# A change to a kernel

A Trainium2 kernel in raw Bass for eight cores. Each change is traced through the code before it is run; then its result is given, and at the end why.

## The inputs

From the reference program:

~~~python
kernel_name = 'mk_conv_attn_hybrid_d2_conv_nhwc256_r4_cf2033'
~~~

The reference program's inputs, by name, type and shape, before any split over the cores:

~~~text
x: float32 [8, 56, 56, 64]
L0_conv_W: float32 [64, 64]
L1_attn_g_ffn1: float32 [64]
L1_attn_b_ffn1: float32 [64]
L1_attn_g_mhsa: float32 [64]
L1_attn_b_mhsa: float32 [64]
L1_attn_g_conv: float32 [64]
L1_attn_b_conv: float32 [64]
L1_attn_g_ffn2: float32 [64]
L1_attn_b_ffn2: float32 [64]
L1_attn_g_out: float32 [64]
L1_attn_b_out: float32 [64]
L1_attn_f1_ng: float32 [64]
L1_attn_f1_nb: float32 [64]
L1_attn_f1_w1: float32 [256, 64]
L1_attn_f1_b1: float32 [256]
L1_attn_f1_w2: float32 [64, 256]
L1_attn_f1_b2: float32 [64]
L1_attn_f2_ng: float32 [64]
L1_attn_f2_nb: float32 [64]
L1_attn_f2_w1: float32 [256, 64]
L1_attn_f2_b1: float32 [256]
L1_attn_f2_w2: float32 [64, 256]
L1_attn_f2_b2: float32 [64]
L1_attn_a_ng: float32 [64]
L1_attn_a_nb: float32 [64]
L1_attn_qkv_w: float32 [192, 64]
L1_attn_qkv_b: float32 [192]
L1_attn_rel_w: float32 [4, 16]
L1_attn_out_w: float32 [64, 64]
L1_attn_out_b: float32 [64]
L1_attn_c_ng: float32 [64]
L1_attn_c_nb: float32 [64]
L1_attn_pw1_w: float32 [128, 64]
L1_attn_pw1_b: float32 [128]
L1_attn_dw_w: float32 [64, 31]
L1_attn_dw_b: float32 [64]
L1_attn_bn_g: float32 [64]
L1_attn_bn_b: float32 [64]
L1_attn_pw2_w: float32 [64, 64]
L1_attn_pw2_b: float32 [64]
L1_ffn_gate_w: float32 [64, 16]
L1_ffn_gate_b: float32 [16]
L1_ffn_w1: float32 [16, 64, 128]
L1_ffn_w2: float32 [16, 64, 128]
L1_ffn_w3: float32 [16, 128, 64]
~~~

## The kernel

This version passes the check below. Parts that the changes do not touch are left out, as marked.

~~~python
from contextlib import ExitStack
import math
import numpy as np
import concourse.bass as bass
from concourse import mybir
from concourse.alu_op_type import AluOpType as ALU
ACT = mybir.ActivationFunctionType
AX = mybir.AxisListType
F32 = mybir.dt.float32
F16 = mybir.dt.float16
U32 = mybir.dt.uint32
ds = bass.ds
NCORES, SIDE, C = 8, 56, 64
T = SIDE * SIDE
# ... lines 15 to 22 left out
HEADS, HD = 4, 16
QC = 448
NQC = T // QC
AWIDTHS = [192, 384, 512, 512, 512, 512, 512]
NAC = len(AWIDTHS)
AT0 = [sum(AWIDTHS[:i]) for i in range(NAC + 1)]
AW = max(AWIDTHS)
ATILE, HTILE = 128, 64
QT = AW // ATILE
assert AT0[NAC] == T and AWIDTHS[0] % HTILE == 0 and all(w % ATILE == 0 for w in AWIDTHS[1:])
# ... lines 33 to 40 left out
SCORE_ROWS = 32
MROW = 3 * SCORE_ROWS
# ... lines 43 to 49 left out
          "g_out", "b_out", "f1_b2", "f2_b2", "out_b", "dw_b", "bn_g", "bn_b", "pw2_b",
          "pw1_ba", "pw1_bg"] + [f"f1_b1_{i}" for i in range(FK)] + [f"f2_b1_{i}" for i in range(FK)]
PCOL = {n: i for i, n in enumerate(PARAMS)}
DERIVED = ["bn_scale", "bn_bias", "eps5", "eps_sq"] + [f"cb_{n}" for n in ("ffn1", "mhsa", "conv", "ffn2")]
PCOL.update({n: len(PARAMS) + i for i, n in enumerate(DERIVED)})
TABLES = ["ident", "center", "mean", "sum", "gnmix", "dup0", "dup1", "headsum", "fold"]
TAB = {n: i for i, n in enumerate(TABLES)}
LN_EXP = "natural_log_exp_and_others"
EPS = 1e-5
LN_T, LN_F1, LN_MHSA, LN_A, LN_CONV, LN_C, LN_FFN2, LN_F2, LN_OUT, LN_T2 = range(10)
def build(nc, x, tables, trig, iota, sel, params, dw, w_conv, w_f1u, w_f1d, w_f2u, w_f2d,
          wqk, wv, wo, w_pw1, w_pw2, w_gate, b_gate, w_e1, w_e2, w_e3, out):
    with ExitStack() as ctx:
        def sb(name, shape, dt=F32):
            return ctx.enter_context(nc.sbuf_tensor(name, shape, dt))
        def sem(name):
            return ctx.enter_context(nc.semaphore(name))
        tab = sb("tab", [128, len(TABLES), 128])
        ident16 = sb("ident16", [128, 128], F16)
        iota_sb = sb("iota_sb", [128, EXPERTS])
        par = sb("par", [128, len(PCOL)])
        dw_sb = sb("dw_sb", [128, TAPS])
        dwdiag = sb("dwdiag", [128, PE_TAPS, C])
        wconv_sb = sb("wconv_sb", [128, 2, C])
        f1u, f1d = sb("f1u", [128, FB, 128]), sb("f1d", [128, FK, C])
        f2u, f2d = sb("f2u", [128, FB, 128]), sb("f2d", [128, FK, C])
        wqk_sb = sb("wqk_sb", [FEAT, 2, 128])
        wv_sb, wo_sb = sb("wv_sb", [FEAT, 128]), sb("wo_sb", [128, C])
        cscaled = sb("cscaled", [128, 4, 128])
        CS = {n: cscaled[:, i, :] for i, n in enumerate(("ffn1", "mhsa", "conv", "ffn2"))}
        shift = sb("shift", [C, FEAT])
        pw1_sb, pw2_sb = sb("pw1_sb", [128, 2, 128]), sb("pw2_sb", [128, 128])
        gate_sb, gate16, gateb = sb("gate_sb", [128, EXPERTS]), sb("gate16", [128, EXPERTS], F16), sb("gateb", [128, EXPERTS])
        e_hi, e_lo = sb("e_hi", [128, EXPERTS, HID], F16), sb("e_lo", [128, EXPERTS, HID], F16)
        e3 = sb("e3", [128, EXPERTS, C])
        sel16 = sb("sel16", [128, EXPERTS // 2, 128], F16)
        xt = sb("xt", [TOK, NHT, 128])
        X = sb("X", [128, HALF])
        U = sb("U", [128, HALF])
        G = sb("G", [128, HALF])
        Z = sb("Z", [128, HALF])
        Z2 = sb("Z2", [128, HALF])
        XHL = sb("XHL", [128, 2, T], F16)
        OS = XHL[:, :, :].rearrange("p a t -> p (a t)").bitcast(F32)
        QB = sb("QB", [128, HEADS, T], F16)
        KB = sb("KB", [128, HEADS, T], F16)
        DPX = QB[0:TOK, 0:2, :].rearrange("p h t -> p (h t)")[:, 0:NTT * 128].rearrange("p (n e) -> p n e", e=128)
        DPT = QB[:, 2, :]
        CE = QB[:, 0, :].bitcast(F32)
        SQ = QB[:, 1, :].bitcast(F32)
        SD = QB[:, 2, :].bitcast(F32)
        RS = QB[:, 3, :].bitcast(F32)
        hall = sb("hall", [128, T])
        hS, QP = hall[0:FEAT, :], hall[:, :].bitcast(F16).rearrange("p (e t) -> p e t", e=2)
        lone = sb("lone", [128, 2])
        V = sb("V", [128, KT, 128])
        vf = V[:, :, :].rearrange("p k n -> p (k n)")
        OUT = vf[0:TOK, 0:NTT * C].rearrange("p (n c) -> p n c", c=C)
        LG, OH, DP = [vf[0:TOK, NTT * (C + i * EXPERTS):NTT * (C + (i + 1) * EXPERTS)].rearrange("p (n e) -> p n e", e=EXPERTS)
                      for i in range(3)]
        T0 = V[:, :, 0:C]
        PR = sb("PR", [128, 5, HEADS, AW])
        prf = PR[:, :, :, :].rearrange("p a h n -> p (a h n)")
        RL = prf[:, 0:5 * 2 * CH].rearrange("p (a n) -> p a n", a=5)
        NSM = 5
        SM = prf[:, 5 * 2 * CH:(5 + NSM) * 2 * CH].rearrange("p (a n) -> p a n", a=NSM)
        FA = prf[:, 0:2 * FB * CH].rearrange("p (a f n) -> p a f n", a=2, f=FB)
        NH = 4
        SL = prf[:, 0:NH * QC].rearrange("p (a n) -> p a n", a=NH)
        HB = prf[:, NH * QC:2 * NH * QC].rearrange("p (a n) -> p a n", a=NH)
        DB, TM, OF = [prf[:, k * QC:(k + 2) * QC].rearrange("p (a n) -> p a n", a=2) for k in (2 * NH, 2 * NH + 2)] \
            + [prf[:, (2 * NH + 4) * QC:(2 * NH + 5) * QC]]
        CI, CX = [prf[:, k * (HALF + 2 * PAD):(k + 1) * (HALF + 2 * PAD)] for k in range(2)]
        SWAPS = [slice(CH * c + 2 * PAD if c else 0, CH * (c + 1) + 2 * PAD) for c in range(NCH)]
        SWAP_PARTS = [c + 1 for c in range(NCH)]
        kbf = KB[:, :, :].rearrange("p h t -> p (h t)").bitcast(F32)
        stage = kbf[:, 0:EXPERTS * HID].rearrange("p (e n) -> p e n", e=EXPERTS)
        stage3 = kbf[:, 2 * EXPERTS * HID:2 * EXPERTS * HID + EXPERTS // 2 * 128].rearrange("p (q n) -> p q n", n=128)
        HI4 = [Z2[:, :].bitcast(F16), G[:, :].bitcast(F16)]
        Q4, K4 = HI4
# ... lines 130 to 135 stand in the diff
        st6 = sb("st6", [128, NCH, 6])
        gn = sb("gn", [128, 8])
        top = sb("top", [TOK, NTT, 8])
        topi = sb("topi", [TOK, NTT, 8], U32)
        topf = sb("topf", [TOK, NTT, 2])
        gw = sb("gw", [TOK, 4, NTT])
        ps = ctx.enter_context(nc.psum_tensor("ps", [128, 8, 512], F32))
        first_loaded, weights_loaded, prepared = sem("first_loaded"), sem("weights_loaded"), sem("prepared")
        shift_made, shift_applied, eps_made = sem("shift_made"), sem("shift_applied"), sem("eps_made")
        bias_ready, x_loaded, stored = sem("bias_ready"), sem("x_loaded"), sem("stored")
        def isem(name):
            return sem(name)
        x_turned, x_copied = isem("x_turned"), isem("x_copied")
        gn_stat, gn_step, gn_mean, gn_var, gn_sd, gn_done = [
            isem(n) for n in ("gn_stat", "gn_step", "gn_mean", "gn_var", "gn_sd", "gn_done")]
        gsq_ready, nrm_ready, nclip_ready, nsd_ready, ninv_ready, xn_ready = [
            isem(n) for n in ("gsq_ready", "nrm_ready", "nclip_ready", "nsd_ready", "ninv_ready", "xn_ready")]
        dup_ready, hi_ready, lo_ready = isem("dup_ready"), isem("hi_ready"), isem("lo_ready")
        t_ready, t_copied = isem("t_ready"), isem("t_copied")
        sim_ready, relu_ready, simsq_ready, y_part, y_added = [
            isem(n) for n in ("sim_ready", "relu_ready", "simsq_ready", "y_part", "y_added")]
        cen_ready, csq_ready, csq_kept, var_ready, sd_ready, rstd_ready, norm_ready = [
            isem(n) for n in ("cen_ready", "csq_ready", "csq_kept", "var_ready", "sd_ready", "rstd_ready", "norm_ready")]
        log_kept, cen_kept, scale_kept, u_scaled = isem("log_kept"), isem("cen_kept"), isem("scale_kept"), isem("u_scaled")
# ... lines 160 to 165 stand in the diff
        max_ready, mstep, mrow_ready, mq_ready = [isem(n) for n in ("max_ready", "mstep", "mrow_ready", "mq_ready")]
        max_read = [isem("max_read_even"), isem("max_read_odd")]
        den_ready, lden_ready, rden_ready, on_ready, proj_ready = [
            isem(n) for n in ("den_ready", "lden_ready", "rden_ready", "on_ready", "proj_ready")]
        glu_ready, sig_ready, ci_ready, halo_ready, tap_done, swap_ready, half_added, pec_ready, conv_ready, act_ready, pw2_ready = [
            isem(n) for n in ("glu_ready", "sig_ready", "ci_ready", "halo_ready", "tap_done", "swap_ready", "half_added", "pec_ready", "conv_ready", "act_ready", "pw2_ready")]
        gate_ready, tanh_ready = isem("gate_ready"), isem("tanh_ready")
        route_step = [isem("route_step_first"), isem("route_step_rest")]
        tok_ready, tok_copied = isem("tok_ready"), isem("tok_copied")
        h_ready, gsilu_ready, hid_ready, eo_ready, scaled_ready, sum_done, fin_ready, fin_added = [
            isem(n) for n in ("h_ready", "gsilu_ready", "hid_ready", "eo_ready", "scaled_ready", "sum_done", "fin_ready", "fin_added")]
        dp_zeroed, dp_turned, dp_copied, spread_ready, spread_copied = [
            isem(n) for n in ("dp_zeroed", "dp_turned", "dp_copied", "spread_ready", "spread_copied")]
        shift_added, out_added = isem("shift_added"), isem("out_added")
        SIM_SLOTS, RELU_SLOTS, SQ_SLOTS = 3, 5, NSM
        EXP_SLOTS, PV_SLOTS = 3, 5
        HID_SLOTS, EO_SLOTS = 3, 2
        CREDITS = [(relu_ready, SIM_SLOTS), (simsq_ready, RELU_SLOTS), (y_part, SQ_SLOTS),
                   (exp_ready, EXP_SLOTS), (o_part, PV_SLOTS), (o_copied, 1),
                   (max_read[0], 1), (max_read[1], 1), (hid_ready, HID_SLOTS), (eo_ready, EO_SLOTS), (scaled_ready, 2), (spread_copied, 1),
                   (sum_done, 2), (fin_ready, 1), (fin_added, 1)]
        def tb(name):
            return tab[:, TAB[name], :]
        def pc(name, n=128):
            return par[0:n, PCOL[name]:PCOL[name] + 1]
        def hcol(c):
            return slice(c * CH, (c + 1) * CH)
        def act_power(act, n, ready, logs, powers, src, dst, bias, power, count, scale=1.0):
            for c in range(count + 1):
                if c < count:
                    ready(c)
                    act.activation(SD[:, hcol(c % NCH)], src(c), ACT.Ln, bias=bias, scale=scale).then_inc(logs, 1)
                if c >= 1:
                    act.wait_ge(logs, n + c)
                    act.activation(dst[:, hcol((c - 1) % NCH)], SD[:, hcol((c - 1) % NCH)], ACT.Exp, scale=power).then_inc(powers, 1)
        def load_image(sp):
            for h in range(2):
                sp.dma_start(xt[:, :, 64 * h:64 * h + 64],
                             x[HALF * h:HALF * (h + 1), :].rearrange("(n p) c -> p n c", p=TOK)
                             ).then_inc(x_loaded, 16)
        with nc.Block() as block:
            first_loads = [(tab[:, :, :], tables), (wconv_sb[:, :, :], w_conv)]
            loads = [(par[:, 0:len(PARAMS)], params), (wqk_sb[:, :, :], wqk), (wv_sb[:, :], wv), (f1u[:, :, :], w_f1u),
                     (f2u[:, :, :], w_f2u), (pw1_sb[:, :, :], w_pw1), (stage[0:C], w_e1[0:C]), (stage[C:2 * C], w_e2[C:2 * C]), (stage3, sel),
                     (iota_sb[:, :], iota), (dw_sb[:, :], dw), (f1d[:, :, :], w_f1d), (f2d[:, :, :], w_f2d), (wo_sb[:, :], wo),
                     (pw2_sb[:, :], w_pw2), (gate_sb[:, :], w_gate), (gateb[:, :], b_gate), (e3[:, :, :], w_e3),
                     (hS[TRIG0:FEAT, :], trig)]
            @block.sync
            def _(sp):
                for s, n in CREDITS:
                    sp.sem_inc(s, n)
                load_image(sp)
                for dst, src in loads:
                    sp.dma_start(dst, src).then_inc(weights_loaded, 16)
            NB = (NHT + 3) // 4
            def bank_cols(k):
                n = min(4, NHT - 4 * k)
                return slice(4 * TOK * k, 4 * TOK * k + n * TOK), n * TOK
            pieces = []
            for j in range(KT):
                lo, hi = key0(j), key0(j) + 128
                if hi <= HALF or lo >= HALF:
                    pieces.append((j, 0, hi - lo, int(lo >= HALF), lo % HALF))
                else:
                    cut = HALF - lo
                    assert cut == 32
                    pieces += [(j, 0, 32, 0, lo), (j, 32, 32, 1, 0), (j, 64, 64, 1, 32)]
            TB = 7
            NTB = (KT + TB - 1) // TB
            SUPPORTS_AT = [(0, CH // 128), (CH // 128, 11), (11, len(pieces))]
            @block.tensor
            def _(pe):
                def supports(first, end):
                    for i, (j, p, m, h, lo) in enumerate(pieces[:end]):
                        if i >= first:
                            mm = pe.matmul(ps[p:p + m, j // TB, C * (j % TB):C * (j % TB) + C], G[:, lo:lo + m],
                                           wconv_sb[:, h, :], start=True, stop=True)
                            if i == len(pieces) - 1 or pieces[i + 1][0] // TB > j // TB:
                                mm.then_inc(t_ready, 1)
# ... lines 245 to 261 left out
                for u in range(2 * NCH):
# ... lines 263 to 268 left out
                    half = slice(C * h, C * (h + 1))
# ... lines 270 to 304 left out
            def _(dve):
# ... lines 306 to 327 left out
                for u in range(2 * NCH):
                    c, h = u // 2, u % 2
                    cols = slice(HALF * h + CH * c, HALF * h + CH * (c + 1))
# ... lines 331 to 335 left out
        with nc.Block() as block:
            NSIM = NCH * KT
            assert NSIM % 2 == 0
            def pe_sims(pe, n):
# ... lines 340 to 343 left out
                for t, (key_part, part) in enumerate(terms):
                    for h in range(2):
                        rows = slice(C * h, C * (h + 1))
                        mm = pe.matmul(ps[:, 2 * s + h, 0:CH], XHL[rows, key_part, key0(j):key0(j) + 128],
                                       XHL[rows, part, ds(i * CH + HALF * h, CH)], start=(t == 0), stop=(t == len(terms) - 1))
# ... lines 349 to 368 left out
            SHIFT_COLS = [slice(128, 384), slice(384, 512)]
# ... lines 370 to 401 left out
            def _(pool):
# ... lines 403 to 433 left out
                qcols = wqk_sb[:, 0, :].rearrange("f (h r) -> f h r", r=SCORE_ROWS)[:, :, 0:HD]
                step(pool.tensor_scalar(qcols, qcols, HD ** -0.5, None, ALU.mult))
                step(pool.memset(XM[:, :, :], 0.0))
                step(pool.memset(KB[MROW:MROW + 2, :, :], MSCALE))
# ... lines 438 to 508 left out
        def kept_by(n, c):
            return NCH + 2 * (n - 1) + (c + 1) // 2 if n else c + 1
        def dve_square_kept(dve, n, c, src):
            dve.wait_ge(cen_kept, kept_by(n, c))
            dve.tensor_tensor(SQ[:, hcol(c)], src[:, hcol(c)], src[:, hcol(c)], ALU.mult).then_inc(csq_kept, 1)
        def dve_norm_chunk(dve, n, dst, c, shift=None):
            dve.wait_ge(rstd_ready, NCH * n + c + 1)
            if c % 2:
                dve.wait_ge(cen_kept, kept_by(n, c))
                dve.tensor_tensor(dst[:, hcol(c)], CE[:, hcol(c)], RS[:, hcol(c)], ALU.mult).then_inc(norm_ready, 1)
            elif shift:
                dve.scalar_tensor_tensor(dst[:, hcol(c)], ps[:, c, 0:CH], pc(shift), RS[:, hcol(c)], ALU.add, ALU.mult).then_inc(norm_ready, 1)
            else:
                dve.tensor_tensor(dst[:, hcol(c)], ps[:, c, 0:CH], RS[:, hcol(c)], ALU.mult).then_inc(norm_ready, 1)
        def dve_norm_pair(dve, n, dst, dst2, shift):
            for step in DVE_PAIR:
                m, what, c = step_of(n, step)
                if what == "k":
                    dve_keep(dve, m, c, CE, shift if m > n else None)
                elif what == "s":
                    dve_square_kept(dve, m, c, CE)
                elif m == n:
                    dve_norm_chunk(dve, n, dst, c)
                else:
                    dve_norm_chunk(dve, m, dst2, c, shift)
        def ffn_bank(c):
            return 4 * ((c + 1) % 2)
        def pe_ffn(pe, f, n, up, down):
            for c in range(NCH + 1):
                if c < NCH:
                    pe.wait_ge(norm_ready, NCH * n + c + 1)
                    for k in UP_ORDER:
                        half = slice(C * (k // FK), C * (k // FK + 1))
                        if c == 0:
                            pe.wait_ge(sd_ready, NCH * n + min(k + 2, NCH))
                        elif c == 1:
                            pe.wait_ge(norm_ready, NCH * n + max(k, c) + 1)
                        elif k == DOWN_BANK:
                            pe.wait_ge(u_ready, FFN_U[f] + c - 1)
                        pe.matmul(ps[:, ffn_bank(c) + k, 0:CH], up[half, k, :], Z2[half, hcol(c)], start=True, stop=True).then_inc(up_ready, 1)
                if c >= 1:
                    pe.wait_ge(silu_ready, NCH * f + c)
                    for k in range(FK):
                        for h in range(2):
                            mm = pe.matmul(ps[64 * h:64 * h + 64, ffn_bank(c - 1) + DOWN_BANK, 0:CH], down[:, k, :], FA[:, (c - 1) % 2, FK * h + k, :],
                                           start=(k == 0), stop=(k == FK - 1))
                    mm.then_inc(down_ready, 1)
        def act_ffn(act, f, bias):
            for c in range(NCH):
                if c >= 2:
                    act.wait_ge(down_ready, NCH * f + c - 1)
                for n, k in enumerate(UP_ORDER):
                    act.wait_ge(up_ready, FB * (NCH * f + c) + n + 1)
                    a = act.activation(FA[:, c % 2, k, :], ps[:, ffn_bank(c) + k, 0:CH], ACT.Silu, bias=pc(f"{bias}_{k % FK}"))
                a.then_inc(silu_ready, 1)
        def dve_ffn(dve, f, bias):
            for c in range(NCH):
                dve.wait_ge(down_ready, NCH * f + c + 1)
                dve.scalar_tensor_tensor(U[:, hcol(c)], ps[:, ffn_bank(c) + DOWN_BANK, 0:CH], pc(bias), U[:, hcol(c)], ALU.add, ALU.add).then_inc(u_ready, 1)
        UP_ORDER = [FK * h + k for k in range(FK) for h in range(2)]
        DOWN_BANK = FB - 1
        assert UP_ORDER[-1] == DOWN_BANK
        FFN_U = [0, 3 * NCH]
        PROJ_U, CONV_U = NCH, 2 * NCH
        def chunk(m):
            return slice(AT0[m], AT0[m] + AWIDTHS[m])
        def full_tiles(m):
            return AWIDTHS[m] // ATILE
        def half_tile(m):
            return AWIDTHS[m] % ATILE > 0
        def steps_per_kc(m):
            return HEADS // 2 * full_tiles(m) + half_tile(m)
        def steps_of(m):
            return NQC * steps_per_kc(m)
        def steps_before(m):
            return sum(steps_of(k) for k in range(m))
        def max_columns(m):
            return HEADS * full_tiles(m) + HEADS // 2 * half_tile(m)
        def heads_of(m, pair):
# ... lines 588 to 603 stand in the diff
                return QM[:, h, queries], K4[:, keys]
            if n < HEADS // 2 * full_tiles(m):
                t, pair = divmod(n, 2)
                for e in range(2):
                    q, k = operands(heads_of(m, pair)[e], slice(AT0[m] + ATILE * t, AT0[m] + ATILE * (t + 1)))
                    mm = pe.matmul(ps[:, bank + e, 0:QC], q, k, start=True, stop=True)
            else:
                for h in range(HEADS):
                    half = slice(HTILE * (h % 2), HTILE * (h % 2 + 1))
                    q, k = operands(h, slice(AT0[m + 1] - HTILE, AT0[m + 1]))
                    mm = pe.matmul(ps[half, bank + h // 2, 0:QC], q, k, start=True, stop=True)
            mm.then_inc(max_ready, 1)
        def dve_max_step(dve, m, p):
            g = steps_before(m) + p
            kc, n = divmod(p, steps_per_kc(m))
            dve.wait_ge(max_ready, g + 1)
            dve.tensor_reduce(pmx[:, 2 * n:2 * n + 2, kc:kc + 1], ps[:, 3 + 2 * (g % 2):5 + 2 * (g % 2), 0:QC],
                              AX.X, ALU.max).then_inc(max_read[g % 2], 1)
        def dve_max_of_chunk(dve, m):
            n, steps = max_columns(m), steps_before(m + 1)
            for slot in range(2):
                dve.wait_ge(max_read[slot], 1 + (steps + 1 - slot) // 2)
            dve.tensor_reduce(mx[:, 0:n], pmx[:, 0:n, :], AX.X, ALU.max).then_inc(mstep, 1)
            dve.wait_ge(mstep, m * 4 + 1)
            dve.tensor_scalar(mx[:, 0:n], mx[:, 0:n], -1.0 / MSCALE, None, ALU.mult).then_inc(mstep, 1)
            dve.wait_ge(mstep, m * 4 + 2)
            dve.tensor_copy(XM[:, 0:n, 0], mx[:, 0:n]).then_inc(mstep, 1)
            dve.wait_ge(mstep, m * 4 + 3)
            dve.tensor_tensor(XM[:, 0:n, 1], mx[:, 0:n], XM[:, 0:n, 0], ALU.subtract).then_inc(mstep, 1)
        def pe_max_rows(pe, m, bank):
            pe.wait_ge(mstep, m * 4 + 4)
            for h in range(HEADS):
                out_rows = slice(32 * h, 32 * h + 32)
                for t in range(full_tiles(m)):
                    mm = pe.matmul(ps[out_rows, bank, ATILE * t:ATILE * (t + 1)], XM[:, max_column(m, t, h), :], ident16[:, :],
                                   start=True, stop=True)
                if half_tile(m):
                    half = slice(HTILE * (h % 2), HTILE * (h % 2 + 1))
                    mm = pe.matmul(ps[out_rows, bank, AWIDTHS[m] - HTILE:AWIDTHS[m]], XM[half, HEADS * full_tiles(m) + h // 2, :],
                                   ident16[half, half], start=True, stop=True)
            mm.then_inc(mrow_ready, 1)
        def act_max_rows(act, m, bank):
            act.wait_ge(mrow_ready, m + 1)
            for h in range(HEADS):
                act.activation(QB[MROW:MROW + 2, h, chunk(m)], ps[32 * h:32 * h + 2, bank, 0:AWIDTHS[m]], ACT.Copy).then_inc(mq_ready, 1)
        with nc.Block() as block:
            QKBANK, VBANK = [0, 1], [2, 7]
            VGROUPS = (KT + 3) // 4
            VALUES_AFTER = [10, 12, 14, 16, 18, 20, 20]
            assert QKBANK[0] != VBANK[(VGROUPS - 1) % 2]
            PER_KC = steps_per_kc(0)
            assert AWIDTHS[0] <= QC
            @block.tensor
            def _(pe):
                def project(i):
                    pe.wait_ge(norm_ready, NCH * LN_A + min((QC * (i + 1) - 1) // CH + 1, NCH))
                    for part in range(2):
                        u = 2 * i + part
                        if u >= 2:
                            pe.wait_ge(qk_copied, u - 1)
                        pe.matmul(ps[:, QKBANK[part], 0:QC], wqk_sb[:, part, :], hS[:, QC * i:QC * (i + 1)],
                                  start=True, stop=True).then_inc(qk_ready, 1)
                def project_values(g):
                    if g >= 2:
                        pe.wait_ge(v_copied, g - 1)
                    for j in range(4 * g, min(4 * g + 4, KT)):
                        mm = pe.matmul(ps[:, VBANK[g % 2], 128 * (j % 4):128 * (j % 4) + 128], hS[:, key0(j):key0(j) + 128], wv_sb[:, :], start=True, stop=True)
                    mm.then_inc(v_ready, 1)
                pe_norm_pair(pe, LN_T, X, Z, CS["ffn1"], ready2=norm_ready)
                pe_ffn(pe, 0, LN_F1, f1u, f1d)
                pe_norm_pair(pe, LN_MHSA, U, Z, CS["mhsa"], u_ready, 0, norm_ready, NCH * LN_MHSA)
                project(0)
                project(1)
                pe.wait_ge(norm_ready, NCH * (LN_A + 1))
                pe.wait_ge(qm_ready, HEADS)
                for kc in range(NQC):
                    pe.wait_ge(qk_hi, 2 * (kc + 1))
                    for n in range(PER_KC):
                        pe_max_step(pe, 0, PER_KC * kc + n)
                        if n < 2 and 2 * kc + n + 2 < NQC:
                            project(2 * kc + n + 2)
# ... lines 685 to 692 stand in the diff
                    act.wait_ge(v_ready, k + 1)
                    n = min(4, KT - 4 * k)
                    m = KDUP if n == 1 else 0
                    act.activation(V[m:128, 4 * k:4 * k + n, :], ps[m:128, VBANK[k % 2], 0:128 * n].rearrange("p (j n) -> p j n", n=128), ACT.Copy).then_inc(v_copied, 1)
                act.preload_act_table_set(LN_EXP)
                for step in ACT_PAIR:
                    m, what, c = step_of(LN_T, step)
                    if what == "e":
                        act_rstd(act, m, c)
                    elif what == "s":
                        if m == LN_F1:
                            act_square(act, m, c, "cb_ffn1")
                            continue
                        act.wait_ge(cen_kept, kept_by(m, c))
                        act.activation(SQ[:, hcol(c)], U[:, hcol(c)], ACT.Square).then_inc(csq_ready, 1)
                    elif m == LN_F1:
                        act_log(act, m, c)
                    else:
                        act.wait_ge(var_ready, NCH * m + c + 1)
                        act.activation(G[:, hcol(c)], ps[:, 4 + c, 0:CH], ACT.Ln, bias=pc("eps5")).then_inc(log_kept, 1)
                        act_log(act, m, c, "eps_sq", 1.0 + EPS)
                for c in range(NCH):
                    act.wait_ge(log_kept, c + 1)
                    act.activation(G[:, hcol(c)], G[:, hcol(c)], ACT.Exp, scale=-0.5).then_inc(scale_kept, 1)
                act_ffn(act, 0, "f1_b1")
                act.preload_act_table_set(LN_EXP)
                act_norm_pair(act, LN_MHSA, "cb_mhsa")
                for i in range(NQC):
                    for part in range(2):
                        u = 2 * i + part
                        bank = ps[:, QKBANK[part], 0:QC]
                        act.wait_ge(qk_ready, u + 1)
                        act.activation(HI4[part][:, QC * i:QC * (i + 1)], bank, ACT.Copy).then_inc(qk_hi, 1)
                        if u >= 4:
                            act.wait_ge(low_ready, u - 3)
                        act.activation(F4[:, u % 4, :], bank, ACT.Copy).then_inc(qk_copied, 1)
                for k in range(VGROUPS):
                    copy_values(k)
                act_max_rows(act, 0, QKBANK[0])
            @block.vector
            def _(dve):
                for step in "u0 u1 s1 u2 n0 u3 s3 n1 n2 K1 S1 n3 N0 K3 S3 N1 N2 N3".split():
                    m, what, c = step_of(LN_T, step)
                    if what == "u":
                        dve_keep(dve, m, c, U)
                    elif what == "k":
                        dve_keep(dve, m, c, CE, "cb_ffn1")
                    elif what == "s":
                        dve_square_kept(dve, m, c, CE if m == LN_F1 else U)
                    elif m == LN_F1:
                        dve_norm_chunk(dve, m, Z2, c, "cb_ffn1")
                    else:
                        dve.wait_ge(rstd_ready, c + 1)
                        dve.wait_ge(cen_kept, kept_by(m, c))
                        dve.tensor_tensor(Z[:, hcol(c)], U[:, hcol(c)], RS[:, hcol(c)], ALU.mult).then_inc(norm_ready, 1)
                for c in range(NCH):
                    dve.wait_ge(scale_kept, c + 1)
                    dve.wait_ge(cen_kept, c + 1)
                    dve.tensor_tensor(U[:, hcol(c)], U[:, hcol(c)], G[:, hcol(c)], ALU.mult).then_inc(u_scaled, 1)
                dve.wait_ge(u_scaled, NCH)
                dve_ffn(dve, 0, "f1_b2")
                for step in DVE_PAIR:
                    m, what, c = step_of(LN_MHSA, step)
                    if what == "k":
                        dve_keep(dve, m, c, CE, "cb_mhsa" if m == LN_A else None)
                        continue
                    if what == "s":
                        dve_square_kept(dve, m, c, CE)
                        continue
                    if m == LN_MHSA:
                        dve_norm_chunk(dve, m, Z, c)
                        continue
                    dve.wait_ge(rstd_ready, NCH * LN_A + c + 1)
                    for h in range(2):
                        r = slice(64 * h, 64 * h + 64)
                        if c % 2:
                            dve.wait_ge(cen_kept, kept_by(LN_A, c))
                            dve.tensor_tensor(hS[0:64, HALF * h + CH * c:HALF * h + CH * (c + 1)], CE[r, hcol(c)], RS[r, hcol(c)], ALU.mult).then_inc(norm_ready if h else feat_ready, 1)
                            continue
                        dve.scalar_tensor_tensor(hS[0:64, HALF * h + CH * c:HALF * h + CH * (c + 1)], ps[r, c, 0:CH],
                                                 par[r, PCOL["cb_mhsa"]:PCOL["cb_mhsa"] + 1], RS[r, hcol(c)], ALU.add, ALU.mult).then_inc(norm_ready if h else feat_ready, 1)
                dve.wait_ge(qk_hi, 1)
                dve.wait_ge(qm_zeroed, 1)
                for h in range(HEADS):
                    rows = slice(SCORE_ROWS * h, SCORE_ROWS * (h + 1))
                    dve.tensor_copy(QM[rows, h, :], Q4[rows, 0:AWIDTHS[0]]).then_inc(qm_ready, 1)
# ... lines 779 to 784 stand in the diff
                                    src[SCORE_ROWS * h:SCORE_ROWS * (h + 1), :]).then_inc(landed, 16)
# ... lines 786 to 797 stand in the diff
            @block.sync
            def _(sp):
                sp.wait_ge(qk_hi, 2 * NQC)
                for dst, k, src in ((QB, 0, Q4), (KB, 0, K4), (QB, 1, Q4), (KB, 2, K4)):
                    scatter(sp, dst, k, src, high_landed)
        with nc.Block() as block:
            NEXP = KT * HEADS
            LAG = 3
            LAST = NAC - 1
            LAST_SLOTS = 7
            KEY_TILE = 32
            TURN_TILES = 4
            PARTS = "abc"
            ORDER = ["01aV2bc3" for w in AWIDTHS[:-1]] + ["V0123"]
# ... lines 812 to 817 stand in the diff
                if k == 0:
                    pe.wait_ge(o_copied, i + 1)
                pe.wait_ge(exp_ready, i * NEXP + (EXP_SLOTS + HEADS * (k + 1)))
                for h in range(HEADS):
                    mm = pe.matmul(ps[32 * h:32 * h + 32, 7, 0:w], V[:, k, 32 * h:32 * h + 32], PR[:, k % PV_SLOTS, h, 0:w],
                                   start=(k == 0), stop=(k == KT - 1))
                mm.then_inc(o_part, 1)
            ROWS_N = HEADS * (KT - 1)
            def score_bank(i, n):
                return n % LAST_SLOTS if i == LAST else (n + (n >= ROWS_N)) % EXP_SLOTS
            def pe_scores(pe, i, j, h):
                n = HEADS * j + h
                if n < EXP_SLOTS:
                    pe.wait_ge(exp_ready, i * NEXP + min(n + 2, EXP_SLOTS))
                elif i == LAST:
                    if n >= LAST_SLOTS:
                        pe.wait_ge(exp_ready, i * NEXP + (n + 1 + EXP_SLOTS - LAST_SLOTS))
                elif ROWS_N <= n < ROWS_N + EXP_SLOTS - 1:
                    pe.wait_ge(exp_ready, i * NEXP + (n + 2))
                elif n == ROWS_N + EXP_SLOTS - 1:
                    pe.wait_ge(mq_ready, i * HEADS + 2 * HEADS)
                else:
                    pe.wait_ge(exp_ready, i * NEXP + (n + 1))
                if j == 0:
                    pe.wait_ge(mq_ready, i * HEADS + (h + 1))
                for q in range(128 // KEY_TILE):
                    keys = slice(key0(j) + KEY_TILE * q, key0(j) + KEY_TILE * (q + 1))
                    mm = pe.matmul(ps[KEY_TILE * q:KEY_TILE * (q + 1), score_bank(i, n), 0:AWIDTHS[i]], KB[0:MROW + 2, h, keys],
                                   QB[0:MROW + 2, h, chunk(i)], start=True, stop=True)
                mm.then_inc(st_ready, 1)
            def steps_at(i, j, part):
                if j < turn(i):
                    m, first, end, k, of = i + 1, ahead(i + 1), steps_of(i + 1), len(PARTS) * j + part, len(PARTS) * turn(i)
                else:
                    m, first, end, k, of = i + 2, 0, ahead(i + 2), len(PARTS) * (j - turn(i)) + part, len(PARTS) * (KT - turn(i))
                return m, range(first + k * (end - first) // of, first + (k + 1) * (end - first) // of)
            def pe_chunk(pe, i):
                for j in range(KT):
                    for what in ORDER[i]:
                        if what in "0123":
                            pe_scores(pe, i, j, int(what))
                        elif what in PARTS:
                            m, steps = steps_at(i, j, PARTS.index(what))
                            for p in steps:
                                pe_max_step(pe, m, p)
                        elif j >= LAG:
                            pe_values(pe, i, j - LAG)
                        elif i:
                            pe_values(pe, i - 1, KT + j - LAG)
                    if i < LAST and j == KT - 2:
                        pe.wait_ge(exp_ready, i * NEXP + (ROWS_N + 1))
                        pe_max_rows(pe, i + 1, ROWS_N % EXP_SLOTS)
            def act_chunk(act, i):
                for j in range(KT):
                    if j == KT - 1 and i < LAST:
                        act_max_rows(act, i + 1, ROWS_N % EXP_SLOTS)
                    act.wait_ge(o_part, i * KT + (j + 1))
                    for h in range(HEADS):
                        n = HEADS * j + h
                        act.wait_ge(st_ready, i * NEXP + (n + 1))
                        act.activation(PR[:, j % PV_SLOTS, h, 0:AWIDTHS[i]], ps[:, score_bank(i, n), 0:AWIDTHS[i]], ACT.Exp).then_inc(exp_ready, 1)
            def dve_lone_heads(dve):
                for e in range(2):
                    dve.memset(lone[:, e:e + 1], 0.0).then_inc(lone_set, 1)
                dve.wait_ge(lone_set, 2)
                for h in range(HEADS):
                    dve.memset(lone[SCORE_ROWS * h:SCORE_ROWS * (h + 1), h % 2:h % 2 + 1], 1.0).then_inc(lone_set, 1)
                dve.wait_ge(lone_set, 2 + HEADS)
                for e in range(2):
                    dve.tensor_scalar(QP[:, e, :], Q4, lone[:, e:e + 1], None, ALU.mult).then_inc(qp_ready, 1)
            def dve_copy(dve, i):
                dve.wait_ge(o_part, i * KT + (KT + PV_SLOTS))
                dve.tensor_copy(OS[:, chunk(i)], ps[:, 7, 0:AWIDTHS[i]]).then_inc(o_copied, 1)
            @block.tensor
            def _(pe):
                pe.wait_ge(high_landed, 16 * 4 * HEADS)
                pe.wait_ge(low_landed, 16 * 2 * HEADS)
                for i in range(NAC):
                    pe_chunk(pe, i)
# ... lines 897 to 904 left out
            def _(dve):
                dve_lone_heads(dve)
                for m in range(1, NAC):
                    begin = ahead(m)
                    copy_at = begin + (3 * LAG - 2) * (steps_of(m) - begin) // (3 * turn(m - 1))
                    for p in range(begin, steps_of(m)):
                        if p == copy_at and m > 1:
                            dve_copy(dve, m - 2)
                        dve_max_step(dve, m, p)
                    dve_max_of_chunk(dve, m)
                    if m < LAST:
                        for p in range(ahead(m + 1)):
                            dve_max_step(dve, m + 1, p)
                for i in range(LAST - 1, NAC):
                    dve_copy(dve, i)
        with nc.Block() as block:
# ... lines 921 to 941 left out
            ROUTED, GATE_BANK = [slice(0, TC), slice(TC, NTT)], [0, 6]
# ... lines 943 to 983 left out
            def pe_experts(pe, i, first):
                for e in range(EXPERTS):
# ... lines 986 to 990 left out
                    for n, (w, part) in enumerate(terms):
                        for k in range(2):
                            rows = slice(C * k, C * (k + 1))
                            mm = pe.matmul(ps[:, 2 * s + k, 0:QC], w[rows, e, :], XHL[rows, part, ds(i * QC, QC)],
# ... lines 995 to 1076 left out
            def _(pe):
# ... lines 1078 to 1102 left out
                for c in range(NCH):
# ... lines 1104 to 1106 left out
                    for k in range(0, PE_TAPS, 2):
                        for row in range(2):
                            rows = slice(C * row, C * (row + 1))
                            for swapped in range(2):
                                out_half = 1 - row if swapped else row
                                tap, src = k + swapped, CX if swapped else CI
                                mm = pe.matmul(ps[C * out_half:C * (out_half + 1), 4 + 2 * (c % 2) + row, 0:CH], dwdiag[rows, tap, :],
                                               src[rows, CH * c + tap:CH * (c + 1) + tap], start=(k == 0), stop=(k == PE_TAPS - 2))
# ... lines 1115 to 1124 left out
                for u, (c, h) in enumerate(DUPS):
# ... lines 1126 to 1131 left out
                    half = slice(C * h, C * (h + 1))
# ... lines 1133 to 1175 left out
            def _(dve):
# ... lines 1177 to 1247 left out
                def tap(pair, n):
                    k = PE_TAPS + n
                    for c in (2 * pair, 2 * pair + 1):
                        cols = slice(CH * c + k, CH * (c + 1) + k)
# ... lines 1252 to 1292 left out
                for u, (c, h) in enumerate(DUPS):
                    cols = slice(HALF * h + CH * c, HALF * h + CH * (c + 1))
# ... lines 1295 to 1313 left out
            def _(sp):
                for i in range(NQC):
                    sp.wait_ge(fin_added, i + 2)
                    tiles = slice(TC * i, TC * (i + 1))
# ... lines 1318 to 1352 left out
def _layout(d):
# ... lines 1354 to 1374 left out
    for h in range(HEADS):
        rows = slice(HD * h, HD * (h + 1))
        r = a["rel_w"][h]
        for part in range(2):
            col = SCORE_ROWS * h
            wqk[0:C, part, col:col + HD] = a["qkv_w"][C * part:C * (part + 1)][rows].T
            wqk[ONE_ROW, part, col:col + HD] = a["qkv_b"][C * part:C * (part + 1)][rows]
# ... lines 1382 to 1388 left out
        wv[0:C, 32 * h:32 * h + HD] = a["qkv_w"][2 * C:][rows].T
        wv[ONE_ROW, 32 * h:32 * h + HD] = a["qkv_b"][2 * C:][rows]
        wv[ONE_ROW, 32 * h + HD] = 1.0
        wo[32 * h:32 * h + HD] = a["out_w"][:, rows].T
# ... lines 1393 to 1420 left out
~~~

## The check

Each version is built for the chip and then run in the instruction-level simulator with its race detector on. The run must end, and the outputs must be finite and agree with the reference within bounds. A version can fail by a data race, a semaphore race, a deadlock, NaN or inf, wrong values, a read of memory that it has not written, or a refusal by the build. The simulator fills memory that was never written with NaN and refuses most reads of bytes that still belong to an earlier tile.

## Change 1, to the kernel above

~~~diff
--- before.py
+++ after.py
@@ -130,6 +130,7 @@
         F4 = prf[:, 0:4 * QC].rearrange("p (a n) -> p a n", a=4)
         LO4 = [XHL[:, part, :] for part in range(2)]
         QM = prf[:, 2 * FB * CH:2 * FB * CH + HEADS * AWIDTHS[0] // 2].bitcast(F16).rearrange("p (h n) -> p h n", h=HEADS)
+        QM1 = PR[:, 4, :, AWIDTHS[0]:AWIDTHS[0] + AWIDTHS[1] // 2].bitcast(F16)
         XM = sb("XM", [ATILE, QT * HEADS, 32], F16)
         pmx = sb("pmx", [ATILE, QT * HEADS, NQC])
         mx = sb("mx", [ATILE, QT * HEADS])
@@ -160,6 +161,7 @@
         up_ready, silu_ready, down_ready, u_ready = isem("up_ready"), isem("silu_ready"), isem("down_ready"), isem("u_ready")
         feat_ready, qk_ready, qk_hi, qk_copied, low_ready, v_ready, v_copied, v_zeroed = [
             isem(n) for n in ("feat_ready", "qk_ready", "qk_hi", "qk_copied", "low_ready", "v_ready", "v_copied", "v_zeroed")]
+        qm1_zeroed, qm1_ready = isem("qm1_zeroed"), isem("qm1_ready")
         qm_zeroed, qm_ready, lone_set, qp_ready = isem("qm_zeroed"), isem("qm_ready"), isem("lone_set"), isem("qp_ready")
         high_landed, low_landed = isem("high_landed"), isem("low_landed")
         st_ready, exp_ready, o_part, o_copied = [isem(n) for n in ("st_ready", "exp_ready", "o_part", "o_copied")]
@@ -588,16 +590,19 @@
             return (2 * pair, 2 * pair + 1) if m < 2 else (pair, pair + 2)
         def max_column(m, t, h):
             return HEADS * t + (h if m < 2 else 2 * (h % 2) + h // 2)
+        FIRST_AHEAD = 8
         def pe_max_step(pe, m, p):
             g = steps_before(m) + p
             kc, n = divmod(p, steps_per_kc(m))
             keys, bank = slice(QC * kc, QC * (kc + 1)), 3 + 2 * (g % 2)
+            if m == 1 and p == 0:
+                pe.wait_ge(qm1_ready, HEADS)
             if m == 2 and p == 0:
                 pe.wait_ge(qp_ready, 2)
             pe.wait_ge(max_read[g % 2], g // 2 + 1)
             def operands(h, queries):
                 if m == 1:
-                    return QB[0:MROW, h, queries], KB[0:MROW, h, keys]
+                    return QM1[:, h, queries.start - AT0[1]:queries.stop - AT0[1]], K4[:, keys]
                 if m:
                     rows = slice(2 * SCORE_ROWS * (h // 2), 2 * SCORE_ROWS * (h // 2 + 1))
                     return QP[rows, h % 2, queries], K4[rows, keys]
@@ -685,8 +690,12 @@
                         for g, step in enumerate(VALUES_AFTER):
                             if step == PER_KC * kc + n:
                                 project_values(g)
+                for p in range(2):
+                    pe_max_step(pe, 1, p)
                 pe.wait_ge(qk_copied, 2 * NQC)
                 pe_max_rows(pe, 0, QKBANK[0])
+                for p in range(2, FIRST_AHEAD):
+                    pe_max_step(pe, 1, p)
             @block.scalar
             def _(act):
                 def copy_values(k):
@@ -779,6 +788,8 @@
                 for p in range(steps_of(0)):
                     dve_max_step(dve, 0, p)
                 dve_max_of_chunk(dve, 0)
+                for p in range(FIRST_AHEAD):
+                    dve_max_step(dve, 1, p)
             def scatter(queue, dst, k, src, landed):
                 for h in range(HEADS):
                     queue.dma_start(dst[SCORE_ROWS * k:SCORE_ROWS * (k + 1), h, :],
@@ -786,12 +797,20 @@
             @block.gpsimd
             def _(pool):
                 pool.memset(QM[:, :, :], 0.0).then_inc(qm_zeroed, 1)
+                pool.memset(QM1, 0.0).then_inc(qm1_zeroed, 1)
                 pool.memset(V[0:KDUP, KT - 1, :], 0.0).then_inc(v_zeroed, 1)
                 for u in range(2 * NQC):
                     cols = slice(QC * (u // 2), QC * (u // 2 + 1))
                     pool.wait_ge(qk_hi, u + 1)
                     pool.wait_ge(qk_copied, u + 1)
                     pool.tensor_tensor(LO4[u % 2][:, cols], F4[:, u % 4, :], HI4[u % 2][:, cols], ALU.subtract).then_inc(low_ready, 1)
+                    if u == 5:
+                        pool.wait_ge(qm1_zeroed, 1)
+                        pool.wait_ge(low_ready, u + 1)
+                        for h in range(HEADS):
+                            rows = slice(SCORE_ROWS * h, SCORE_ROWS * (h + 1))
+                            pool.tensor_copy(QM1[rows, h, :], Q4[rows, AT0[1]:AT0[2]]).then_inc(qm1_ready, 1)
+                            pool.wait_ge(qm1_ready, h + 1)
                 pool.wait_ge(low_ready, 2 * NQC)
                 for dst, k, src in ((KB, 1, LO4[1]), (QB, 2, LO4[0])):
                     scatter(pool, dst, k, src, low_landed)
@@ -812,6 +831,8 @@
             def turn(i):
                 return KT - TURN_TILES
             def ahead(m):
+                if m == 1:
+                    return FIRST_AHEAD
                 return steps_of(m - 1) * (KT - turn(m - 2)) // KT if 2 <= m < NAC else 0
             def pe_values(pe, i, k):
                 w = AWIDTHS[i]
~~~

### Trace

1. Hunks in order.
 - `QM1`: a view of `PR[:, 4, :, 192:384]` as F16, shape [128, 4, 384].
 - New semaphores `qm1_zeroed` and `qm1_ready`.
 - `pe_max_step`: `FIRST_AHEAD = 8`, a wait at m=1 p=0, and m=1 operands now `QM1` and `K4` instead of `QB` and `KB`.
 - Attention-projection block, tensor queue: m=1 steps 0 and 1 before `pe_max_rows(pe, 0, ...)`, steps 2 to 7 after it.
 - Vector queue: eight m=1 steps after `dve_max_of_chunk(dve, 0)`.
 - Pool: memset of `QM1`, then four copies at u == 5.
 - `ahead(1)` goes from 0 to 8.

2. Sizes. T = 3136 and HALF = 1568. `DOWN_BANK = FB - 1`, and `ffn_bank` places a group at bank 0 or 4, which fits FB = 4. With NCH = 4, CH = 392. AT0 begins 0, 192, 576. `steps_per_kc(0)` = 2·1+1 = 3, so `steps_of(0)` = 21. `steps_per_kc(1)` = 2·3 = 6, so `steps_of(1)` = 42. m=1 steps have g = 21 to 62.

3. Where does `QM1` lie, and who else uses those bytes? Slot 4 starts at float 8192. Head h covers 8192+512h+192 to +384: 8384–8576, 8896–9088, 9408–9600 and 9920–10112, inside 10240. In the same block `FA` is 0–3136, `QM` is 3136–3520 and `F4` is 0–1792. `RL` and `SM` end at 10·784 = 7840, and `OF` ends at 13·448 = 5824. None reaches 8384. No new SBUF tensor is made.

4. Is the view legal? The innermost step is 1 and the run is 192 floats, so it becomes 384 halves; the head step 512 floats becomes 1024 halves. The start, float 8384, is aligned. It is a bitcast of a strided slice, while `QM` bitcasts a contiguous run. Arithmetically every dimension converts exactly. The Trainium skill does not say how the builder treats it, so a small residue of doubt remains.

5. Are the operands within bounds? Queries for m=1 start at 192+128t, so minus `AT0[1]` gives 0–128, 128–256 and 256–384. `half_tile(1)` is 384 % 128 > 0, false, so the half branch never runs. The stationary operand is [128, 128] and the moving `K4[:, keys]` is [128, 448], both F16 on 128 partitions; the output is 448 floats, under one bank.

6. Is `QM1` fully written before its first read? The memset covers all 128 partitions and four heads. The copies put `Q4[32h:32h+32, 192:576]` into head h: 384 columns on both sides. They need Q4 columns up to 576, in pieces i=0 (0–448) and i=1 (448–896). Piece i=1 part 0 is u=2, and `pool.wait_ge(qk_hi, u + 1)` at u=5 asks for 6, so it is complete. `pool.wait_ge(qm1_zeroed, 1)` orders memset and copies. Each copy is followed by `pool.wait_ge(qm1_ready, h + 1)`, so increments are ordered. The PE wait for `HEADS` = 4 then closes on all four.

7. Could the Pool wait on `low_ready` lock up? At u=5 it asks for 6, exactly the increments issued on Pool by then, all by itself. ACT at u=8 waits for `low_ready` 5, met already; at u=9 it wants 6. PE's `project` calls need only `qk_copied`. All precede the PE wait on `qm1_ready`, so no cycle forms.

8. PE and DVE handshake at the seam. `max_read` starts at 1 in each slot.
 - g=21 (slot 1, banks 5 and 6) waits for 11: credit 1 plus reads g=1,3,…,19, ten of them.
 - g=22 (slot 0, banks 3 and 4) waits for 12: 1 plus eleven even reads 0..20.
 - Both need only m=0 reads, which DVE issues before `dve_max_of_chunk(dve, 0)`.
 - g=23 wants 12, meaning g=21 was read. PE reaches it after `pe_max_rows`, whose wait is `mstep` 4; DVE reads g=21 after issuing that fourth step. No circle.
 - Last in this block: g=28, slot 0, wants 15 = 1 + 14 reads (0..26).

9. Can `dve_max_of_chunk(dve, 0)` count wrongly if PE runs ahead? Its waits are 1+(22)//2 = 12 for slot 0 and 1+21//2 = 11 for slot 1. Only DVE increments after the credit, and m=1 reads come later in its queue, so the counts mean m=0 only.

10. Does the first m=1 write to `pmx` overtake the chunk-0 reduce? `dve.wait_ge(mstep, m * 4 + 1)` passes only after the reduce has finished, and stands before. `XM` and `mx` are not written by the m=1 steps in this block.

11. PSUM banks here: max steps use 3–6, QK uses 0 and 1, values use 2 and 7, the max rows use 0. Steps 0 and 1 moved ahead of `pe.wait_ge(qk_copied, 2 * NQC)` do not touch bank 0. Closed.

12. Key data: steps 0–7 reach kc = 0 and 1, keys 0–896. The preceding kc loop waited for `qk_hi` 14, so all of K4 exists. The sync queue's scatters only read Q4 and K4.

13. Next block. `steps_at(0, j, part)` now runs from 8 to 42, and DVE runs `range(8, 42)`; both use `ahead(1)`. g=29, slot 1, wants 15: 1 + reads 1..27 odd = 15. At the end of m=1, slot 0 needs 1+64//2 = 33 = 1+32 even reads, slot 1 needs 1+31 = 32 = 1+31 odd reads. `ahead(2)` does not call `ahead(1)`, so it is unaltered.

14. Does an exp destroy `QM1` while it is being read? Chunk 0 writes `PR[:, j % 5, h, 0:192]`, stopping where `QM1` starts within each head. Chunk 1 at j=4 writes columns 0:384 and does overlap. The last m=1 step is issued at i=0 before j reaches `turn(0)`. Matmuls complete in program order, and ACT waits for `st_ready` of chunk 1's scores, issued much later. Closed by `act.wait_ge(st_ready, i * NEXP + (n + 1))`.

15. Does the value matmul read leftovers of `QM1`? Chunk 0 reads 0:192 only, and chunk 1 reads slot 4 after its own exp wrote 0:384.

16. K4 in that block is also read for m ≥ 2, so its bytes must last that long anyway; `QP` goes to `hall`. The ACT lines 897–904 are left out.

17. Values. m=1 maxima lose the low-part terms, using high·high alone as m=0 and m ≥ 2 do. The maximum is only a softmax shift, and a small error cancels in the division. `heads_of` and `max_column` for m < 2 pair heads (0,1), (2,3); the zeroed rows of `QM1[:, h]` isolate head h in K4's 128 rows.

18. Weighing: counts, bytes and head layout all agree. The riskiest access is chunk 1's exp over `QM1`, closed by the `st_ready` wait behind in-order matmuls; the strided bitcast is the remaining doubt. The forecast is that the version passes.

Verdict before the run: it passes the check (chance of passing: 88 in 100).

### Result

The version passed the check. It also gave the right result on a Trainium2 chip.

## Why change 1 passed

A near version failed with a data race:

~~~text
RaceCondition: Serialization hazard (Pool instruction with Q7 core 2 reading SBUF partitions 32-47 then Pool instruction with Q7 core 0 reading SBUF partitions 32-47): the earlier instruction is Pool instruction #61 and engine Pool is only synchronized with Pool instructions through #57 when the current instruction issues; two Q7 cores both reading, or both writing, the same 16 SBUF partitions at the same time can corrupt data and hang the Pool engine (seen on trn2 hardware). Make the Pool engine wait for the earlier instruction's completion before it issues the current one.
Earlier instruction:
[cut]
~~~

From that version to this one:

~~~diff
--- before.py
+++ after.py
@@ -807,7 +807,9 @@
                     if u == 5:
                         pool.wait_ge(qm1_zeroed, 1)
+                        pool.wait_ge(low_ready, u + 1)
                         for h in range(HEADS):
                             rows = slice(SCORE_ROWS * h, SCORE_ROWS * (h + 1))
                             pool.tensor_copy(QM1[rows, h, :], Q4[rows, AT0[1]:AT0[2]]).then_inc(qm1_ready, 1)
+                            pool.wait_ge(qm1_ready, h + 1)
                 pool.wait_ge(low_ready, 2 * NQC)
                 for dst, k, src in ((KB, 1, LO4[1]), (QB, 2, LO4[0])):
~~~

The fragile place is the four Pool copies of 32 partitions placed among the `LO4` subtractions, which cover 128 partitions. Settled map: Q7 cores are counted from the operand's start partition. In the u=5 `pool.tensor_tensor`, which starts at 0, core 2 therefore reads partitions 32-47. In the h=1 copy, which starts at 32, core 0 reads them. Program order does not hold one core behind another; the Trainium skill's GPSIMD page says this too.

`pool.wait_ge(low_ready, u + 1)` asks for 6 and so waits for that subtraction.

The near version lacks the line, and its message names exactly this crossing, core 2 then core 0 on 32-47. Its numbers fit: at u=5, `qk_copied` 6 implies ACT had passed `low_ready` 2, so Pool was synchronized through u=1. Four subtractions later is u=5, as #61 is four after #57. The u=5 and h=1 pair is likely, since the instruction text is cut.

After the copies, `pool.wait_ge(qm1_ready, h + 1)` at h=3 has reached 4. The u=6 subtraction, whose core 2 reads 32-47 again, thus cannot overlap a copy. The copies themselves touch disjoint partitions. For the near version only the simulator's report is shown; no chip run of it is given. The rule comes from the message and the settled map.

The trace in hindsight. The outcome was reached without closing the real risk: no step maps Q7 cores to partitions. Step 7 treats `low_ready` 6 only as a possible lock-up, and step 6 uses the `qm1_ready` waits only to say "increments are ordered". Step 18 names chunk 1's exp as riskiest, but the near failure lay in the Pool copies.

Step 7 is false in "`project` calls need only `qk_copied`": `project` also waits for `norm_ready`. No cycle follows from it.

The recounted `max_read` waits hold: 11, 12, 12 and 15 for g=21, 22, 23 and 28, then 15 for g=29.

The result settles the strided bitcast doubt of step 4 and the accuracy argument of step 17. Step 2 took NCH, CH and FB from unprinted definitions; step 16 left ACT lines open.

To carry over. When a Pool instruction on a partition slice with a nonzero start is put between Pool instructions over all 128 partitions, map each Q7 core from each operand's start and check for a completion wait both before and after the slice instructions.
